# A change to a kernel

A Trainium2 kernel in raw Bass. Each change is traced through the code before it is run; then its result is given, and at the end why.

## The inputs

From the reference program:

~~~python
kernel_name = 'mk_seq_preln_d1_jaxref_r4_f49497'
_drawn_inputs = setup_inputs
def setup_inputs(seed: int=0):
    np.random.seed(seed)
    _w = jnp.asarray
    def _L0_attn_setup():
        import jax, jax.numpy as jnp
        import numpy as np
        D_MODEL = 512
        GN_EPS = 1e-05
        key = jax.random.key(seed)
        ks = jax.random.split(key, 6)
        B, T, D = (4, 512, D_MODEL)
        s = 1.0 / np.sqrt(D)
        return {'x': jax.random.normal(ks[0], (B, T, D), dtype=jnp.float32), 'Wr': jax.random.normal(ks[1], (D, D), dtype=jnp.float32) * s, 'Wk': jax.random.normal(ks[2], (D, D), dtype=jnp.float32) * s, 'Wv': jax.random.normal(ks[3], (D, D), dtype=jnp.float32) * s, 'Wo': jax.random.normal(ks[4], (D, D), dtype=jnp.float32) * s, 'decay': jnp.ones((D,), dtype=jnp.float32) * 0.99, 'gn_weight': jnp.ones((D,), dtype=jnp.float32), 'gn_bias': jnp.zeros((D,), dtype=jnp.float32)}
    _L0_attn_in = _L0_attn_setup()
    def _L0_ffn_setup():
        import jax, jax.numpy as jnp
        import numpy as np
        E = 64
        K = 4
        H = 512
        I = 384
        C = 64
        B, S = (1, 512)
        key = jax.random.key(seed)
        ks = jax.random.split(key, 8)
        sh = 1.0 / np.sqrt(H).astype(np.float32)
        si = 1.0 / np.sqrt(I).astype(np.float32)
        return {'x': jax.random.normal(ks[0], (B, S, H), jnp.float32), 'w_router': jax.random.normal(ks[1], (E, H), jnp.float32) * sh, 'w_gate': jax.random.normal(ks[2], (E, H, I), jnp.float32) * sh, 'w_up': jax.random.normal(ks[3], (E, H, I), jnp.float32) * sh, 'w_down': jax.random.normal(ks[4], (E, I, H), jnp.float32) * si, 'w_sh_gate': jax.random.normal(ks[5], (H, I), jnp.float32) * sh, 'w_sh_up': jax.random.normal(ks[6], (H, I), jnp.float32) * sh, 'w_sh_down': jax.random.normal(ks[7], (I, H), jnp.float32) * si}
    _L0_ffn_in = _L0_ffn_setup()
    _d = {'L0_attn_x': _L0_attn_in['x'], 'L0_attn_Wr': _L0_attn_in['Wr'], 'L0_attn_Wk': _L0_attn_in['Wk'], 'L0_attn_Wv': _L0_attn_in['Wv'], 'L0_attn_Wo': _L0_attn_in['Wo'], 'L0_attn_decay': _L0_attn_in['decay'], 'L0_attn_gn_weight': _L0_attn_in['gn_weight'], 'L0_attn_gn_bias': _L0_attn_in['gn_bias'], 'L0_ffn_w_router': _L0_ffn_in['w_router'], 'L0_ffn_w_gate': _L0_ffn_in['w_gate'], 'L0_ffn_w_up': _L0_ffn_in['w_up'], 'L0_ffn_w_down': _L0_ffn_in['w_down'], 'L0_ffn_w_sh_gate': _L0_ffn_in['w_sh_gate'], 'L0_ffn_w_sh_up': _L0_ffn_in['w_sh_up'], 'L0_ffn_w_sh_down': _L0_ffn_in['w_sh_down']}
    _x0 = _d['L0_attn_x']
    _d['L0_attn_x'] = jax.random.normal(jax.random.fold_in(jax.random.key(seed), 1), (2, 1024, 512), dtype=_x0.dtype)
    del _x0
    return _d
def setup_inputs(seed=0):
    import zlib
    import numpy as np
    out = dict(_drawn_inputs(seed))
    spreads = {'L0_attn_decay': (0.9900000095367432, 0.2),
     'L0_attn_gn_weight': (1.0, 0.2),
     'L0_attn_gn_bias': (0.0, 0.1)}
    factors = {}
    for name, (base, spread) in spreads.items():
        noise = np.random.default_rng([zlib.crc32(name.encode()), seed]).standard_normal(out[name].shape)
        drawn = base * np.exp(spread * noise) if base else spread * noise
        out[name] = jnp.asarray(drawn.astype(out[name].dtype))
    for name, factor in factors.items():
        out[name] = (out[name] * factor).astype(out[name].dtype)
    return out
~~~

## The kernel

This version passes the check below. Parts that the changes do not touch are left out, as marked.

~~~python
from contextlib import ExitStack
import concourse.bass as bass
from concourse import mybir
F32 = mybir.dt.float32
F32R = mybir.dt.float32r
# ... lines 6 to 11 stand in the diff
P = 128
SEQS, T, D = 2, 1024, 512
TOKENS = SEQS * T
KC = D // P
TILES = T // P
HALF = 512
STEPS = KC * T // HALF
E, TOPK, I, C = 64, 4, 384, 64
IC = I // P
ROW = D + E
LN_EPS = 1e-5
SENTINEL, TAKEN = -3.0e38, -3.3e38
# ... lines 24 to 29 stand in the diff
FILL = 2 * PIECES * 16
ADD = 16
LEAD = 4
TAIL = 3
SHARED = TOKENS // P - LEAD
LATE = TOKENS // P - LEAD
FIRST = 2
def moe_block(nc, x, wr, wk, wv, wo, decay, gn_w, gn_b, w_router, w_gate, w_up, w_down,
# ... lines 38 to 43 stand in the diff
        def sem2(name):
            return [sem(f"{name}{u}") for u in range(2)]
        bank = [ctx.enter_context(nc.psum_tensor(f"bank{i}", [P, 512], F32)) for i in range(8)]
# ... lines 47 to 53 stand in the diff
            at = top[0]
            top[0] += size
            return at
        def tile(name, shape, dt=F32, at=None):
            size = 4
            for n in shape[1:]:
                size *= n
            return nc.alloc_sbuf_tensor_at(name, shape, dt, offset=room((size + 31) // 32 * 32) if at is None else at)
        K4 = 4 * T
        ident = tile("ident", [P, P])
# ... lines 64 to 69 left out
        ramp_at = room(HALF * 4)
        ramp = tile("ramp", [P, HALF], at=ramp_at)
        router_sb = tile("router_sb", [P, KC, E])
        wo_at = room(2 * KC * D * 4)
        wo_hi, wo_lo = (tile(f"wo_{n}", [P, KC, D], F32R, at=wo_at + i * KC * D * 4) for i, n in enumerate(("hi", "lo")))
        row_w, row_b = tile("row_w", [P, D]), tile("row_b", [P, D])
        w_at = [room(2 * 3 * W * 4) for _ in range(2)]
        assert 3 * 2 * KC * P == 2 * W
# ... lines 78 to 81 left out
        ring = [tile(f"ring{i}", [P, D], at=ring_at + i * 2048) for i in range(RING)]
        assert ring_at + RING * 2048 <= top[0]
        xhi_at = room(4 * K4)
        x_at = (xhi_at, w_at[0] + 12 * K4)
        x_hi, x_lo = ([tile(f"x_{part}{h}", [P, KC, HALF], F32R, at=x_at[h] + side * 2 * K4) for h in range(2)]
                      for side, part in enumerate(("hi", "lo")))
        scale_at, inv_at, out_at = room(4 * K4), room(4 * K4), room(8 * K4)
        scale, inv = tile("scale", [P, KC, T], at=scale_at), tile("inv", [P, KC, T], at=inv_at)
        out_hi, out_lo = (tile(f"out_{n}", [P, KC, T], F32R, at=out_at + i * 4 * K4) for i, n in enumerate(("hi", "lo")))
        raw = [tile(f"{n}_raw", [P, KC, D], at=out_at + i * 2 * K4) for i, n in enumerate(("wr", "wv", "wk", "wo"))]
        rx_at, vx_at, st_at = room(K4), room(K4), room(K4)
        r_sb = [tile(f"r_sb{u}", [P, HALF], at=rx_at + u * 2048) for u in range(2)]
        v_sb = [tile(f"v_sb{u}", [P, HALF], at=vx_at + u * 2048) for u in range(2)]
        state = [tile(f"state{u}", [P, HALF], at=st_at + u * 2048) for u in range(2)]
        carry = tile("carry", [P, KC])
        row = tile("row", [P, D], at=st_at)
        pos_i = tile("pos_i", [P, T], I32, at=st_at)
        xin_at, xn_at, xw_at = room(K4), room(K4), room(K4)
        xin = [tile(f"xin{u}", [P, D], at=a) for u, a in enumerate((xin_at, xin_at + 2048, st_at + 2048))]
        xn = [tile(f"xn{u}", [P, D], at=xn_at + u * 2048) for u in range(2)]
        kv = tile("kv", [P, HALF], at=xw_at)
        x2_second = tile("x2_second", [P, TILES, D], at=inv_at)
        x2 = [ring[n % RING] for n in range(TILES)] + [x2_second[:, n, :] for n in range(TILES)]
        xw_spots = [xw_at, xw_at + 2048, vx_at, vx_at + 2048]
        xw_ring = [tile(f"xw_ring{i}", [P, D], at=a) for i, a in enumerate(xw_spots)]
        xw = [xw_ring[n % 4] for n in range(TILES)] + [tile(f"xw{n}", [P, D], at=(xin_at if n < 2 else scale_at) + n * 2048) for n in range(TILES)]
        xwT_ring = [tile(f"xwT{i}", [P, KC, P], at=a) for i, a in enumerate((rx_at, rx_at + 2048, vx_at, vx_at + 2048))]
        xwT_late = [tile(f"xwT_late{i}", [P, KC, P], at=(wo_at + 4 * ROW * 4, wo_at + 2 * ROW * 4, wo_at + 2 * ROW * 4 + 2048, st_at)[i]) for i in range(4)]
# ... lines 110 to 120 left out
        logits_at = room(TILES * (E + 4) * 4)
        logits = tile("logits", [P, TILES, E + 4], at=logits_at)
        top8 = tile("top8", [P, TILES, 8])
        pick8 = tile("pick8", [P, TILES, 8])
# ... lines 125 to 139 stand in the diff
        arena_end = top[0]
        top[0] = xhi_at
        sh_sb = tile("sh_sb", [P, 3, W])
        xT = tile("xT", [P, KC, P], at=xn_at + 2048)
        xS = [tile(f"xS{r}", [P, KC, P], at=wo_at + 4 * ROW * 4 + W * 4 + r * 2048) for r in range(2)]
        assert 4 * ROW * 4 + W * 4 + 2 * 2048 <= 2 * KC * D * 4 + 2 * D * 4
        sg, gu = ([tile(f"{name}{n}", [P, I], at=None if n < 1 else xw_at + i * I * 4) for n in range(2)]
                  for i, name in enumerate(("sg", "gu")))
        guT = [tile(f"guT{n}", [P, IC, P], at=None if n < 1 else st_at + 2048) for n in range(2)]
        y, y_low = tile("y", [P, D], F32R, at=ramp_at), tile("y_low", [P, D], F32R, at=logits_at)
        ym = [tile(f"ym{u}", [P, D]) for u in range(2)]
        same_at = [room(P * 4) for _ in range(2)]
        same = [tile(f"same{u}", [P, P], F32R, at=a) for u, a in enumerate(same_at)]
        same_whole = [tile(f"same_whole{u}", [P, P], at=a) for u, a in enumerate(same_at)]
# ... lines 154 to 164 stand in the diff
        w_at.append(out_at)
        assert out_at + 2 * 3 * W * 4 <= vx_at
        w_sb = [tile(f"w_sb{n}", [P, 3, 2, W], at=a) for n, a in enumerate(w_at)]
        xg = [[tile(f"xg{r}{u}", [P, ROW], at=wo_at + (2 * r + u) * ROW * 4) for u in range(2)] for r in range(2)]
# ... lines 169 to 175 left out
        def pair_bank(j, u):
            return ps_d[j == GROUPS - 1 and u == 1]
# ... lines 178 to 181 left out
        def in_parts(j, u):
            return has_shared(j + u)
        def gate_up(p, e, k):
            return matrix(p, e, k).rearrange("p (c n) -> p c n", c=KC)
        def down(p, e):
            return matrix(p, e, 2).rearrange("p (c n) -> p c n", c=IC)
        sh_gu = [sh_sb[:, w, :].rearrange("p (c n) -> p c n", c=KC) for w in range(2)]
# ... lines 189 to 198 stand in the diff
        def landed(j, u):
            return (2 * j + 1 + u + sum(b < j + u for b in BATCHES)) * ADD
        def turned_stores(i):
            return 16 * len(range(i, LATE, 4))
        def need(eng, s, v):
            if v > 0:
                eng.wait_ge(s, v)
# ... lines 206 to 240 left out
        x2_stored, xw_stored, xwT_stored = ([sem(f"{n}{i}") for i in range(4)] for n in ("x2_stored", "xw_stored", "xwT_stored"))
# ... lines 242 to 248 left out
        across_ready = sem("across_ready")
        tok_ready, tok_turned, idx_ready = sem("tok_ready"), sem("tok_turned"), sem("idx_ready")
        w_full = [[sem(f"w_full{k}_{i}") for i in range(SLOTS + (k < 2))] for k in range(3)]
        xg_full = [sem2(f"xg_full{r}") for r in range(2)]
        xg_turned, xT_ready, wcol_ready = sem2("xg_turned"), sem2("xT_ready"), sem2("wcol_ready")
        xS_full = [sem(f"xS_full{r}") for r in range(2)]
        g_ready, u_ready, sg_ready, gu_ready, gu_turned, guT_ready, d_ready = (
# ... lines 256 to 262 stand in the diff
        def xin_place(n):
            if n < TILES and n not in (4, 5):
                i = n % 6
# ... lines 266 to 281 left out
        class Steps:
            def __init__(self, eng, s):
                self.eng, self.s, self.base, self.n = eng, s, 0, 0
            def then(self, ins, apart=False):
                self.n += 1
                ins.then_inc(self.s, 1)
                self.eng.wait_ge(self.s, self.base + self.n)
                if apart:
                    self.eng.nop(nofuse=True)
        block = ctx.enter_context(nc.Block())
        @block.sync
        def _(sp):
            def load_x(n, place):
                dst, full, _ = place(n)
# ... lines 296 to 312 left out
            for i, w in enumerate((wr, wv, wk)):
# ... lines 314 to 347 left out
            for k, w in enumerate((sh_gate, sh_up, sh_down)):
# ... lines 349 to 358 left out
            sp.wait_ge(row_ready, SEQS)
# ... lines 360 to 366 left out
            for i in range(4):
                sp.wait_ge(x2_stored[i], turned_stores(i))
                sp.wait_ge(xw_stored[i], 16 * SEQS * TILES // 4)
# ... lines 370 to 375 stand in the diff
                if p > 4:
                    load_down(p - 2)
                if p % 2 and 2 <= (p - 1) // 2 - FIRST < SHARED:
# ... lines 379 to 381 left out
            load_down(2 * GROUPS - 2)
            load_down(2 * GROUPS - 1)
            sp.wait_ge(added, landed(GROUPS - 1, 1))
        @block.gpsimd
        def _(pool):
            seq = Steps(pool, pool_seq)
            pool.iota(pos_i[:, :], pattern=[[1, T]], base=0, channel_multiplier=0).then_inc(const_ready, 1)
            pool.memset(minus_half[:, :], -0.5)
            pool.memset(ident[:, :], 0.0).then_inc(ident_steps, 1)
            pool.wait_ge(ident_steps, 1)
            pool.affine_select(out=ident[:, :], in_=ident[:, :], compare_op=ALU.not_equal, fill=1.0,
                               base=0, pattern=[[-1, P]], channel_multiplier=1).then_inc(ident_steps, 1)
            norms = [0]
            def powers(count):
                for _ in range(count):
# ... lines 397 to 405 left out
            for i in (0, 2):
                for c in range(KC):
                    if c == 0:
                        pool.wait_ge(hi_ready, i + 1)
                    ins = pool.tensor_tensor(w_lo[i][:, :, c, :], split(raw[i], c), w_hi[i][:, :, c, :].bitcast(F32), ALU.subtract)
                ins.then_inc(lo_ready, 1)
            powers(2)
            def scale_step(s):
                u, b, c = s % 2, s // STEPS, s % KC
                h = s % STEPS // KC
                t = slice(h * HALF, (h + 1) * HALF)
# ... lines 417 to 419 left out
                pool.tensor_tensor(v_sb[u][:, :], v_sb[u][:, :], inv[:, c, t], ALU.mult).then_inc(vscaled, 1)
                pool.wait_ge(sig_done, s + 1)
                pool.tensor_tensor(r_sb[u][:, :], r_sb[u][:, :], scale[:, c, t], ALU.mult).then_inc(rscaled, 1)
            def out_low(s):
                u, c, h = s % 2, s % KC, s % STEPS // KC
                t = slice(h * HALF, (h + 1) * HALF)
# ... lines 426 to 428 left out
            def add_row(n):
                b = n // TILES
                _, full, value = xc_place(n)
                pool.wait_ge(row_ready, b + 1)
                pool.wait_ge(full, value)
                pool.tensor_tensor(x2[n][:, :], x2[n][:, :], row[:, :], ALU.add).then_inc(xrow_done, 1)
            def mask_weights(b):
                pool.wait_ge(exp_done, b + 1)
                pool.wait_ge(mask_ready, 2 * (b + 1))
                pool.tensor_tensor(wgt[:, :, :], wgt[:, :, :], mask[:, :, :], ALU.mult).then_inc(masked, 1)
            def scale_weights(b):
                pool.wait_ge(sums_ready, b + 1)
                pool.tensor_tensor(wgt[:, :, :], wgt[:, :, :], wsum[:, :, :].to_broadcast([P, TILES, E]),
                                   ALU.mult).then_inc(wgt_ready, 1)
            def shift_x():
# ... lines 444 to 449 left out
                pool.tensor_tensor(shift[u][:, :], neg_mean[u][:, :], rstd[u][:, :], ALU.mult).then_inc(shift_ready, 1)
            def store_weights(b):
                pool.wait_ge(wgt_ready, b + 1)
                pool.dma_start(xw_dram[b * T:(b + 1) * T, D:ROW].rearrange("(i p) e -> p i e", p=P),
# ... lines 454 to 503 left out
            def add_pair(j, u, n):
                pool.wait_ge(midx_ready[u], j + 1)
# ... lines 506 to 508 left out
                pool.indirect_dma_start(out=out[:, :],
# ... lines 510 to 512 left out
                                        compute_op=ALU.add).then_inc(added, ADD)
            def add_group(j):
                add_pair(j, 0, landed(j - 1, 1) if j else 0)
                if j in BATCHES:
# ... lines 517 to 519 left out
                    pool.dma_start(out[(j - FIRST - 2) * P:(j - FIRST + 1) * P, :].rearrange("(a p) m -> p a m", p=P),
                                   yS[:, :, :], accum_op=ALU.add).then_inc(added, ADD)
                add_pair(j, 1, landed(j - 1, 1) if j == GROUPS - 1 else landed(j, 0) + ADD * (j in BATCHES))
            for i in range(4):
                pool.wait_ge(xw_stored[i], 16 * SEQS * TILES // 4)
            pool.wait_ge(wgt_stored, 16 * SEQS)
            pool.wait_ge(idx_ready, 2)
# ... lines 527 to 541 left out
        def _(act):
# ... lines 543 to 549 left out
            def step(s):
# ... lines 551 to 561 left out
                if s == STEPS:
                    act.wait_ge(xw_turned, TILES)
                    for i in range(4):
                        act.wait_ge(xw_stored[i], 16 * TILES // 4)
                act.activation(v_sb[u][:, :], ps_v[u][:, :], ACT.Copy).then_inc(vcopy_done, 1)
            def out_high(s):
# ... lines 568 to 574 left out
                act.activation(out_hi[:, c, h * HALF:(h + 1) * HALF], r_sb[u][:, :], ACT.Copy).then_inc(outhi_done, 1)
# ... lines 576 to 581 left out
            def norm_xw(n):
                u = (TILES + 2 + 2 * n) % 4
                act.wait_ge(shift_ready, 2 * n + 1)
                if n >= 4:
                    act.wait_ge(xw_turned, n - 3)
                    act.wait_ge(xw_stored[n % 4], 16)
# ... lines 588 to 605 left out
            def store_normed(n):
                act.wait_ge(xw_ready, n + 1)
                act.dma_start(xw_dram[n * P:(n + 1) * P, 0:D], xw[n][:, :]).then_inc(xw_stored[n % 4], 16)
# ... lines 609 to 614 left out
            def take_logits(n):
# ... lines 616 to 618 left out
                act.activation(logits[:, n % TILES, 0:E], ps_l[n % 2][:, 0:E], ACT.Copy).then_inc(logit_copied, 1)
# ... lines 620 to 708 left out
            def silu(j, u):
                act.wait_ge(g_ready[u], j + 1)
                need(act, gu_ready[1 - u], j + u)
                act.activation(sg[0][:, :], ps_g[0][:, 0:I], ACT.Silu).then_inc(sg_ready[u], 1)
            def silu_shared(t):
                act.wait_ge(g_ready[2], t + 1)
                need(act, gu_ready[2], t)
                act.activation(sg[1][:, :], ps_g[1][:, 0:I], ACT.Silu).then_inc(sg_ready[2], 1)
            def shared_out(t):
# ... lines 718 to 720 left out
                act.activation(yS[:, t % 3, :], ps_d[1][:, :], ACT.Copy).then_inc(yS_ready, 1)
            def pair_out(j, u):
                act.wait_ge(d_ready[u], j + 1)
                need(act, m_ready[1 - u], j + u)
                act.wait_ge(wcol_ready[u], j + 1)
                y_to = (y if in_parts(j, u) else y_last if j == GROUPS - 1 and u else y_whole)[:, :]
                act.activation(y_to, pair_bank(j, u)[:, :], ACT.Copy, scale=wcol[j % 3][u][:, :]).then_inc(y_out[u], 1)
# ... lines 728 to 747 left out
            def shared_turn_copy(t):
                act.wait_ge(gu_turned[2], t + 1)
                need(act, d_ready[2], t)
                act.activation(guT[1][:, :, :], ps_xt[:, 0:I].rearrange("p (c t) -> p c t", c=IC),
                               ACT.Copy).then_inc(guT_ready[2], 1)
# ... lines 753 to 766 left out
        def _(dve):
            seq = Steps(dve, dve_seq)
            norms = [0, 0]
            def give_variance(var):
                dve.tensor_scalar(var_eps[norms[0] % 4][:, :], var, LN_EPS, None, ALU.add).then_inc(var_ready, 1)
# ... lines 772 to 806 left out
            def step(s):
# ... lines 808 to 810 left out
                dve.tensor_tensor(kv[:, :], ps_k[u][:, :], v_sb[u][:, :], ALU.mult).then_inc(kv_done, 1)
# ... lines 812 to 817 left out
                dve.tensor_tensor(r_sb[u][:, :], state[u][:, :], r_sb[u][:, :], ALU.mult).then_inc(out_done, 1)
# ... lines 819 to 824 left out
            def partition_variance(b):
# ... lines 826 to 829 left out
                dve.scalar_tensor_tensor(out=gtmp[:, 2:3], in0=gtmp[:, 1:2], scalar=gtmp[:, 1:2], in1=gmv[:, 1:2],
                                         op0=ALU.mult, op1=ALU.add).then_inc(gpart_ready, 1)
# ... lines 832 to 841 left out
            def residual(n):
                dve.wait_ge(y_ready, n + 1)
                dve.wait_ge(xrow_done, n + 1)
                dve.scalar_tensor_tensor(out=x2[n][:, :], in0=ps_y[n % 4][:, :], scalar=grstd[:, :], in1=x2[n][:, :],
                                         op0=ALU.mult, op1=ALU.add).then_inc(x2_done, 1)
# ... lines 847 to 850 left out
            def pick(b, h):
                tiles = slice(h * TILES // 2, (h + 1) * TILES // 2)
                dve.wait_ge(logit_copied, b * TILES + tiles.stop)
                for i in range(tiles.start, tiles.stop):
                    dve.max(top8[:, i, :], logits[:, i, 0:E]).then_inc(dve_seq, 1)
                    seq.n += 1
                dve.wait_ge(dve_seq, seq.n)
# ... lines 858 to 860 left out
                dve.tensor_tensor(wgt[:, tiles, :], logits[:, tiles, 0:E],
                                  top8[:, tiles, 0:1].to_broadcast([P, TILES // 2, E]), ALU.subtract).then_inc(diff_ready, 1)
# ... lines 863 to 866 left out
                dve.wait_ge(dve_seq, seq.n)
                dve.tensor_scalar(mask[:, tiles, :], logits[:, tiles, 0:E], TAKEN, None, ALU.is_equal).then_inc(mask_ready, 1)
                seq.then(dve.memset(logits[:, tiles, E:], SENTINEL))
            def make_keys(b):
                dve.wait_ge(mask_turned, 2 * (b + 1))
                dve.scalar_tensor_tensor(out=key[:, 0:HALF], in0=ps_t[0][:, :], scalar=MEMBER, in1=ramp[:, :],
                                         op0=ALU.mult, op1=ALU.add).then_inc(keys_made, 1)
# ... lines 874 to 904 left out
            for c in range(KC):
                ins = dve.tensor_tensor(w_lo[1][:, :, c, :], split(raw[1], c), w_hi[1][:, :, c, :].bitcast(F32), ALU.subtract)
# ... lines 907 to 909 left out
            for c in range(KC):
                dve.tensor_scalar(inv[:, c, :], pos_i[:, :], dec[:, 4, c:c + 1], 30.0,
                                  ALU.mult, ALU.min).then_inc(power_ready, 1)
# ... lines 913 to 918 left out
            for s in range(STEPS):
                if s + 1 < STEPS:
                    invert(s + 1)
                if s in (1, 2):
                    for c in (2 * s - 2, 2 * s - 1):
                        dve.wait_ge(wo_hi_ready, c + 1)
                        dve.scalar_tensor_tensor(out=wo_lo[:, c, :], in0=raw[3][:, c, :], scalar=gnw_sb[:, c:c + 1],
                                                 in1=wo_hi[:, c, :].bitcast(F32), op0=ALU.mult,
# ... lines 927 to 952 left out
            seq.then(dve.tensor_scalar(ramp[E:P, :], ramp[E:P, :], -float(HALF), None, ALU.add))
            for s in range(STEPS, 2 * STEPS):
# ... lines 955 to 966 left out
                elif s == STEPS + 5:
                    seq.then(dve.tensor_scalar(ramp[:, :], ramp[:, :], -float(T), None, ALU.add))
# ... lines 969 to 972 left out
            def gated(j, u):
                dve.wait_ge(sg_ready[u], j + 1)
                dve.wait_ge(u_ready[u], j + 1)
                need(dve, gu_turned[1 - u], j + u)
                dve.tensor_tensor(gu[0][:, :], sg[0][:, :], ps_u[0][:, 0:I], ALU.mult).then_inc(gu_ready[u], 1)
            def turn_copy(j, u):
                dve.wait_ge(gu_turned[u], j + 1)
                need(dve, d_ready[1 - u], j + u)
                dve.tensor_copy(guT[0][:, :, :], ps_ht[:, 0:I].rearrange("p (c t) -> p c t", c=IC)).then_inc(guT_ready[u], 1)
            def gated_shared(t):
                dve.wait_ge(sg_ready[2], t + 1)
                dve.wait_ge(u_ready[2], t + 1)
                need(dve, gu_turned[2], t)
                dve.tensor_tensor(gu[1][:, :], sg[1][:, :], ps_u[1][:, 0:I], ALU.mult).then_inc(gu_ready[2], 1)
            def turn_copy_shared(t):
                dve.wait_ge(gu_turned[2], t + 1)
                need(dve, d_ready[2], t)
                dve.tensor_copy(guT[1][:, :, :], ps_d[1][:, 0:I].rearrange("p (c t) -> p c t", c=IC)).then_inc(guT_ready[2], 1)
# ... lines 991 to 1003 left out
            dve.wait_ge(xw_stored[0], 16 * SEQS * TILES // 4)
            dve.wait_ge(best_moved, 1)
            seq.then(dve.tensor_tensor(slots[:, :], best[0:E, :], ps_u[0][0:E, C - 1::-1], ALU.max))
            seq.then(dve.tensor_scalar(bump[:, :], slots[:, :], MEMBER, MEMBER, ALU.is_ge, ALU.mult))
# ... lines 1008 to 1018 stand in the diff
                dve.wait_ge(d_ready[2], t + 1)
                dve.tensor_tensor(x2[LATE + t][:, :], ps_d[1][:, :], x2[LATE + t][:, :], ALU.add).then_inc(yS_ready, 1)
# ... lines 1021 to 1026 stand in the diff
                    dve.wait_ge(added, landed(j - 1, u))
# ... lines 1028 to 1051 stand in the diff
                dve.wait_ge(wcol_ready[u], j + 1)
# ... lines 1053 to 1064 stand in the diff
                gated(j, 0)
                turn_copy(j, 0)
                if shared and not first:
# ... lines 1068 to 1087 left out
            for j in range(GROUPS):
                group(j)
            merged_out(GROUPS - 1, 1)
        @block.tensor
        def _(pe):
            def turn_x(n):
                pe.wait_ge(xn_ready, n + 1)
                need(pe, xlo_ready, n - 1 if n < TILES else n)
                bank_n = n % 2 if n < TILES else 1
                for c in range(KC):
                    ins = pe.transpose(ps_t[bank_n][:, c * P:(c + 1) * P], chunk(xn[n % 2][:, :], c), ident[:, :])
                ins.then_inc(xn_turned, 1)
            def output_rows():
                pe.wait_ge(vectors_in, 16 * 2)
                pe.wait_ge(raw_in[3], 16)
                for ps, vector in ((ps_v[1], gnw_sb), (ps_k[1], gnb_sb)):
                    for c in range(KC):
                        ins = pe.matmul(ps[:, :], vector[:, c:c + 1].to_broadcast([P, P]), raw[3][:, c, :],
                                        start=(c == 0), stop=(c == KC - 1))
                    ins.then_inc(rows_ready, 1)
            def first_of_second(i, half):
                if half == 0:
                    pe.wait_ge(xlo_ready, TILES + TILES // 2)
                    pe.wait_ge(x2_done, KC + 1 + i)
                    need(pe, (sig_done, vcopy_done)[i], STEPS - 1)
# ... lines 1113 to 1122 left out
            def step(s):
# ... lines 1124 to 1131 left out
                for i, (ps, free, ready) in enumerate(((ps_r, sig_done, r_ready), (ps_v, vcopy_done, v_ready),
# ... lines 1133 to 1137 left out
                    need(pe, free, s - 1)
# ... lines 1139 to 1202 left out
            def move_best():
                pe.wait_ge(best_ready, 1)
                pe.matmul(ps_u[0][0:E, 0:C], ident[:, E:P], best[:, :], start=True, stop=True).then_inc(best_moved, 1)
# ... lines 1206 to 1251 left out
            def late_product(t, w, chunks=range(KC)):
                ps, ready = ((ps_g[1], g_ready[2]), (ps_u[1], u_ready[2]))[w]
                need(pe, (sg_ready, gu_ready)[w][2], t)
                for c in chunks:
                    ins = pe.matmul(ps[:, 0:I], xwT[LATE + t][:, c, :], sh_gu[w][:, c, :],
# ... lines 1257 to 1259 left out
            def shared_product(t, w):
                pe.wait_ge(xS_full[t % 2], 16 * (t // 2 + 1))
                ps, ready = ((ps_g[1], g_ready[2]), (ps_u[1], u_ready[2]))[w]
                pe.wait_ge((sg_ready, gu_ready)[w][2], t + LEAD)
                for c in range(KC):
                    ins = pe.matmul(ps[:, 0:I], xS[t % 2][:, c, :], sh_gu[w][:, c, :],
                                    start=(c == 0), stop=(c == KC - 1))
                ins.then_inc(ready, 1)
            def turn_shared(t, ps):
                pe.wait_ge(gu_ready[2], t + 1)
                if t < TAIL:
                    need(pe, guT_ready[2], t)
                else:
                    pe.wait_ge(yS_ready, t)
                for c in range(IC):
                    ins = pe.transpose(ps[:, c * P:(c + 1) * P], chunk(gu[1][:, :], c, IC), ident[:, :])
                ins.then_inc(gu_turned[2], 1)
            def down_shared(t):
                pe.wait_ge(guT_ready[2], t + 1)
                need(pe, yS_ready, t)
                for c in range(IC):
                    ins = pe.matmul(ps_d[1][:, :], guT[1][:, c, :], sh_dn[:, c, :],
                                    start=(c == 0), stop=(c == IC - 1))
                ins.then_inc(d_ready[2], 1)
            def turn_tokens(j, u):
                pe.wait_ge(xg_full[j % 2][u], 16 * (j // 2 + 1))
                need(pe, xT_ready[1 - u], j + u)
                for c in range(KC):
                    ins = pe.transpose(ps_xt[:, c * P:(c + 1) * P], chunk(xg[j % 2][u][:, 0:D], c), ident[:, :])
# ... lines 1289 to 1303 left out
            pe.transpose(ps_g[0][:, 0:E], tok2[:, :, :].rearrange("e a s -> e (a s)"), ident[0:E, 0:E]).then_inc(tok_turned, 1)
            late_product(2, 1)
            down_shared(1)
# ... lines 1307 to 1317 stand in the diff
                    pe.wait_ge(ylow_ready[u], sum(in_parts(i, u) for i in range(j + 1)))
                    pe.matmul(pair_bank(j, u)[:, :], same[u][:, :], y[:, :], start=True, stop=False)
                    pe.matmul(pair_bank(j, u)[:, :], same[u][:, :], y_low[:, :], start=False, stop=True).then_inc(m_ready[u], 1)
                else:
                    pe.wait_ge(y_out[u], j + 1)
                    pe.matmul(pair_bank(j, u)[:, :], same_whole[u][:, :], y_whole[:, :],
                              start=True, stop=True).then_inc(m_ready[u], 1)
            def merge_last():
                pe.wait_ge(across_ready, 1)
                pe.wait_ge(ym_ready[0], GROUPS)
                pe.matmul(ps_d[0][:, :], across[:, :], y_whole[:, :], start=True, stop=False)
                pe.wait_ge(same_ready[1], GROUPS)
                pe.wait_ge(y_out[1], GROUPS)
                pe.matmul(ps_d[0][:, :], same_whole[1][:, :], y_last[:, :], start=False, stop=True).then_inc(m_ready[1], 1)
            def weights_in(p, k):
                pe.wait_ge(w_full[k][place(p, k)], FILL * (uses(p, k) + 1))
            def gate_and_up(j, u):
                pe.wait_ge(xT_ready[u], j + 1)
                for k, (ps, ready) in enumerate(((ps_g[0], g_ready[u]), (ps_u[0], u_ready[u]))):
                    weights_in(2 * j + u, k)
                    need(pe, (sg_ready, gu_ready)[k][1 - u], j + u)
                    for c in range(KC):
                        for e in range(2):
                            ins = pe.matmul(ps[e * C:(e + 1) * C, 0:I], xT[:, c, e * C:(e + 1) * C],
                                            gate_up(2 * j + u, e, k)[:, c, :], start=(c == 0), stop=(c == KC - 1))
# ... lines 1343 to 1349 stand in the diff
            def down_pair(j, u):
                pe.wait_ge(guT_ready[u], j + 1)
                weights_in(2 * j + u, 2)
                if j == GROUPS - 1 and u == 1:
                    pe.wait_ge(yS_ready, TOKENS // P)
                else:
                    need(pe, ym_ready[1 - u], j + u)
                for c in range(IC):
                    for e in range(2):
                        ins = pe.matmul(pair_bank(j, u)[e * C:(e + 1) * C, :], guT[0][:, c, e * C:(e + 1) * C],
                                        down(2 * j + u, e)[:, c, :], start=(c == 0), stop=(c == IC - 1))
                ins.then_inc(d_ready[u], 1)
            def group(j):
                first, last, shared = j == 0, j == GROUPS - 1, has_shared(j)
# ... lines 1364 to 1371 left out
                        late_product(TAIL, w)
                elif shared:
                    for w in range(2):
# ... lines 1375 to 1381 stand in the diff
                    turn_shared(item(j), ps_d[1])
                turn_gated(j, 1)
                if not last:
                    turn_tokens(j + 1, 0)
# ... lines 1386 to 1392 stand in the diff
            pe.wait_ge(guT_ready[2], TAIL)
            turn_tokens(0, 0)
            for j in range(GROUPS):
# ... lines 1396 to 1400 left out
def kernel(**inputs):
# ... lines 1402 to 1407 left out
    for name in _ARGS:
# ... lines 1409 to 1415 left out
        args.append(nc.dram_tensor(f"in_{name}", a.shape, _mybir.dt.from_np(a.dtype), kind="ExternalInput").ap())
    shape = inputs["L0_attn_x"].shape
    out = nc.dram_tensor("out_dram", (shape[0] * shape[1], shape[2]), F32, kind="ExternalOutput").ap()
# ... lines 1419 to 1421 left out
~~~

## The check

Each version is built for the chip and then run in the instruction-level simulator with its race detector on. The run must end, and the outputs must be finite and agree with the reference within bounds. A version can fail by a data race, a semaphore race, a deadlock, NaN or inf, wrong values, a read of memory that it has not written, or a refusal by the build. The simulator fills memory that was never written with NaN and refuses most reads of bytes that still belong to an earlier tile.

## Change 1, to the kernel above

~~~diff
--- before.py
+++ after.py
@@ -6,6 +6,7 @@
 U32 = mybir.dt.uint32
 I32 = mybir.dt.int32
 BF16 = mybir.dt.bfloat16
+F16 = mybir.dt.float16
 ALU = mybir.AluOpType
 ACT = mybir.ActivationFunctionType
 AX = mybir.AxisListType
@@ -24,6 +25,7 @@
 NORMS = 2 * TILES + 1
 MEMBER = 4096.0
 GROUPS = E // 4
+PAIRS = E // 2
 W = KC * I
 SLOTS = 3
 PIECES = 1
@@ -38,6 +40,7 @@
               sh_gate, sh_up, sh_down, out):
     xw_dram = nc.dram_tensor("xw_dram", [TOKENS, ROW], F32, kind="Internal").ap()
     xt_dram = nc.dram_tensor("xt_dram", [TOKENS // P, P, D], F32, kind="Internal").ap()
+    tok_dram = nc.dram_tensor("tok_dram", [E, C], F16, kind="Internal").ap()
     with ExitStack() as ctx:
         def sem(name):
             return ctx.enter_context(nc.semaphore(name))
@@ -47,7 +50,6 @@
         ps_r, ps_k, ps_v, ps_t = bank[0:2], bank[2:4], bank[4:6], bank[6:8]
         ps_y, ps_l, ps_mean = [ps_r[0], ps_v[0], ps_r[1], ps_v[1]], ps_k, ps_k[1]
         ps_g, ps_u, ps_xt, ps_ht, ps_d = bank[0:2], bank[2:4], bank[4], bank[5], bank[6:8]
-        ps_tok = ps_ht[:, I:I + P]
         start = (nc.sbuf_base + 63) // 64 * 64
         top = [start]
         def room(size):
@@ -125,15 +127,16 @@
         mask = tile("mask", [P, TILES, E], BF16, at=xn_at)
         wgt = tile("wgt", [P, TILES, E], at=xn_at + 2048)
         wsum = tile("wsum", [P, TILES, 1])
-        key = tile("key", [P, HALF + C])
+        key_at = room((HALF + C) * 4)
+        key = tile("key", [P, HALF + C], at=key_at)
         best = tile("best", [P, C])
         slots = tile("slots", [E, C], at=xin_at + 512)
         bump = tile("bump", [E, C], at=xin_at + 768)
         tok2 = tile("tok2", [E, 2, C], at=xin_at)
+        tok_half = tile("tok_half", [E, C], F16, at=xin_at + 1024)
         pair_idx = tile("pair_idx", [P, E // 2], U32)
         pair_tok = tile("pair_tok", [P, E // 2])
         midx = [[tile(f"midx{r}{u}", [P, 1], U32) for u in range(2)] for r in range(3)]
-        tok_col = [tile(f"tok_col{u}", [P, 1]) for u in range(2)]
         twice = tile("twice", [P, 1])
         also, first_idx = tile("also", [P, 1]), tile("first_idx", [P, 1])
         wcol = [[tile(f"wcol{r}{u}", [P, 1]) for u in range(2)] for r in range(3)]
@@ -154,11 +157,14 @@
         y_whole = tile("y_whole", [P, D], at=ramp_at)
         y_last = tile("y_last", [P, D], at=logits_at)
         across = tile("across", [P, P], at=logits_at + TILES * (E + 4) * 4)
-        shared_tok = tile("shared_tok", [P, C])
+        other_tok = [tile(f"other_tok{i}", [P, n * C], F16, at=a)
+                     for i, (n, a) in enumerate(((16, key_at), (8, wo_at + 2 * KC * D * 4 + 2 * D * 4 - 1024), (8, xw_at + 3072)))]
+        last_tok = tile("last_tok", [P, P], F16)
         yS = tile("yS", [P, 3, D], at=vx_at)
         assert st_at == vx_at + K4
         extra_at = inv_at + (LATE - TILES) * 2048 - 2 * W * 4
         assert top[0] <= extra_at
+        assert 2 * I * 4 <= 3072 and 16 * C * 2 <= (HALF + C) * 4
         extra = [[tile(f"extra{k}{e}", [P, W], at=a) for e, a in enumerate(places)]
                  for k, places in enumerate(((extra_at, extra_at + W * 4), (xin_at, wo_at + 4 * ROW * 4)))]
         assert W * 4 <= 3 * 2048
@@ -189,10 +195,14 @@
         sh_dn = sh_sb[:, 2, :].rearrange("p (c n) -> p c n", c=IC)
         def fill_matrix(eng, p, k, experts=range(2)):
             for e in experts:
-                src = (w_gate, w_up, w_down)[k][p * 2 + e].rearrange("(p c) n -> p (c n)", p=P)
+                src = (w_gate, w_up, w_down)[k][p + PAIRS * e].rearrange("(p c) n -> p (c n)", p=P)
                 for h in range(PIECES):
                     cols = slice(h * W // PIECES, (h + 1) * W // PIECES)
                     eng.dma_start(matrix(p, e, k)[:, cols], src[:, cols]).then_inc(w_full[k][place(p, k)], 16)
+        def others(p):
+            i = 0 if p < 16 else 1 + (p - 16) // 8
+            n = p if p < 16 else (p - 16) % 8
+            return other_tok[i][:, n * C:(n + 1) * C]
         def chunk(ap, c, n=KC):
             return ap.rearrange("p (m c) -> p c m", c=n)[:, c, :]
         BATCHES = range(FIRST + 2, FIRST + SHARED, 3)
@@ -256,7 +266,7 @@
             [sem(f"{n}{u}") for u in range(3)]
             for n in ("g_ready", "u_ready", "sg_ready", "gu_ready", "gu_turned", "guT_ready", "d_ready"))
         y_out, ylow_ready, ym_ready, yS_ready = sem2("y_out"), sem2("ylow_ready"), sem2("ym_ready"), sem("yS_ready")
-        tok_col_ready, tok_row_ready = sem2("tok_col_ready"), sem2("tok_row_ready")
+        half_ready, tok_stored, others_in = sem("half_ready"), sem("tok_stored"), sem("others_in")
         same_ready, midx_ready, m_ready = sem2("same_ready"), sem2("midx_ready"), sem2("m_ready")
         pair_tok_ready = sem("pair_tok_ready")
         added = sem("added")
@@ -370,6 +380,17 @@
             fill_matrix(sp, 3, 0)
             sp.wait_ge(u_ready[2], 1)
             fill_matrix(sp, 3, 1, (1,))
+            sp.wait_ge(half_ready, 1)
+            sp.dma_start(tok_dram[:, :], tok_half[:, :]).then_inc(tok_stored, 16)
+            sp.wait_ge(tok_stored, 16)
+            for i, (p, n) in enumerate(((0, 16), (16, 8), (24, 8))):
+                for e in range(2):
+                    q = p + PAIRS * (1 - e)
+                    sp.dma_start(other_tok[i][e * C:(e + 1) * C, :],
+                                 tok_dram[q:q + n, :].rearrange("p c -> (p c)").partition_broadcast(C)).then_inc(others_in, 16)
+            for e in range(2):
+                sp.dma_start(last_tok[:, e * C:(e + 1) * C],
+                             tok_dram[PAIRS * (e + 1) - 1, :].partition_broadcast(P)).then_inc(others_in, 16)
             sp.wait_ge(tok_turned, 1)
             fill_matrix(sp, 3, 1, (0,))
             for p in range(4, 2 * GROUPS):
@@ -1008,11 +1029,12 @@
             seq.then(dve.tensor_tensor(slots[:, :], slots[:, :], bump[:, :], ALU.subtract))
             for h in range(2):
                 dve.tensor_scalar(tok2[:, h, :], slots[:, :], -1.0, float(TOKENS), ALU.mult, ALU.add).then_inc(tok_ready, 1)
+            dve.tensor_scalar(tok_half[:, :], slots[:, :], -1.0, float(TOKENS), ALU.mult, ALU.add).then_inc(half_ready, 1)
             dve.wait_ge(tok_turned, 1)
-            dve.tensor_copy(pair_idx[0:C, :], chunk(ps_g[0][0:C, 0:E], 0, 2)).then_inc(idx_ready, 1)
-            dve.tensor_copy(pair_idx[C:P, :], chunk(ps_g[0][C:P, 0:E], 1, 2)).then_inc(idx_ready, 1)
-            dve.tensor_copy(pair_tok[0:C, :], chunk(ps_g[0][0:C, 0:E], 0, 2)).then_inc(pair_tok_ready, 1)
-            dve.tensor_copy(pair_tok[C:P, :], chunk(ps_g[0][C:P, 0:E], 1, 2)).then_inc(pair_tok_ready, 1)
+            dve.tensor_copy(pair_idx[0:C, :], ps_g[0][0:C, 0:PAIRS]).then_inc(idx_ready, 1)
+            dve.tensor_copy(pair_idx[C:P, :], ps_g[0][C:P, PAIRS:E]).then_inc(idx_ready, 1)
+            dve.tensor_copy(pair_tok[0:C, :], ps_g[0][0:C, 0:PAIRS]).then_inc(pair_tok_ready, 1)
+            dve.tensor_copy(pair_tok[C:P, :], ps_g[0][C:P, PAIRS:E]).then_inc(pair_tok_ready, 1)
             dve.memset(twice[:, :], 0.0).then_inc(pair_tok_ready, 1)
             dve.wait_ge(pair_tok_ready, 3)
             def shared_residual(t):
@@ -1021,6 +1043,9 @@
             shared_residual(0)
             gated_shared(2)
             shared_residual(1)
+            dve.wait_ge(xw_stored[1], 16 * SEQS * TILES // 4)
+            for u in range(2):
+                seq.then(dve.tensor_copy(same[u][:, :], ident[:, :]))
             def merged_out(j, u):
                 dve.wait_ge(m_ready[u], j + 1)
                 if j:
@@ -1028,24 +1053,27 @@
                 from_bank = ps_d[0] if j == GROUPS - 1 else pair_bank(j, u)
                 dve.tensor_copy(ym[u][:, :], from_bank[:, :]).then_inc(ym_ready[u], 1)
             def same_tokens(j, u):
-                dve.wait_ge(tok_col_ready[u], j + 1)
-                dve.wait_ge(tok_row_ready[u], j + 1)
-                if j == GROUPS - 1 and u:
-                    dve.tensor_scalar(across[:, :], ps_tok[:, :], tok_col[0][:, :], None, ALU.is_equal).then_inc(across_ready, 1)
+                p = 2 * j + u
+                tok = pair_tok[:, p:p + 1]
+                same_to = (same if in_parts(j, u) else same_whole)[u]
+                if p == 0:
+                    dve.wait_ge(others_in, 16 * 8)
+                if p == PAIRS - 1:
+                    dve.tensor_scalar(across[:, :], last_tok[:, :], pair_tok[:, p - 1:p], None, ALU.is_equal).then_inc(across_ready, 1)
                     dve.wait_ge(across_ready, 1)
                     seq.then(dve.tensor_reduce(also[:, :], across[:, :], AX.X, ALU.max))
                     dve.scalar_tensor_tensor(out=midx[j % 3][0][:, :], in0=also[:, :], scalar=float(TOKENS), in1=first_idx[:, :],
                                              op0=ALU.mult, op1=ALU.add).then_inc(midx_ready[0], 1)
-                seq.then(dve.tensor_scalar(shared_tok[C:P, :], ps_tok[C:P, 0:C], tok_col[u][C:P, :], None, ALU.is_equal))
-                seq.then(dve.tensor_reduce(twice[C:P, :], shared_tok[C:P, :], AX.X, ALU.max))
-                if j == GROUPS - 1 and u == 0:
+                dve.tensor_scalar(same_to[0:C, C:P], others(p)[0:C, :], tok[0:C, :], None, ALU.is_equal)
+                dve.tensor_scalar(same_to[C:P, 0:C], others(p)[C:P, :], tok[C:P, :], None, ALU.is_equal).then_inc(same_ready[u], 1)
+                dve.wait_ge(same_ready[u], j + 1)
+                seq.then(dve.tensor_reduce(twice[C:P, :], (same_to[C:P, 0:C].bitcast(F32) if in_parts(j, u) else same_to[C:P, 0:C]), AX.X, ALU.max))
+                if p == PAIRS - 2:
                     seq.then(dve.scalar_tensor_tensor(out=first_idx[:, :], in0=twice[:, :], scalar=float(TOKENS),
-                                                      in1=tok_col[u][:, :], op0=ALU.mult, op1=ALU.add))
+                                                      in1=tok, op0=ALU.mult, op1=ALU.add))
                 else:
                     dve.scalar_tensor_tensor(out=midx[j % 3][u][:, :], in0=twice[:, :], scalar=float(TOKENS),
-                                             in1=tok_col[u][:, :], op0=ALU.mult, op1=ALU.add).then_inc(midx_ready[u], 1)
-                same_to = same if in_parts(j, u) else same_whole
-                dve.tensor_scalar(same_to[u][:, :], ps_tok[:, :], tok_col[u][:, :], None, ALU.is_equal).then_inc(same_ready[u], 1)
+                                             in1=tok, op0=ALU.mult, op1=ALU.add).then_inc(midx_ready[u], 1)
             def low_part(j, u):
                 dve.wait_ge(y_out[u], j + 1)
                 need(dve, m_ready[1 - u], j + u)
@@ -1053,12 +1081,10 @@
                 dve.scalar_tensor_tensor(out=y_low[:, :], in0=pair_bank(j, u)[:, :], scalar=wcol[j % 3][u][:, :],
                                          in1=y[:, :].bitcast(F32), op0=ALU.mult, op1=ALU.subtract).then_inc(ylow_ready[u], 1)
             def columns(j, u):
-                k = j * 4 + D + 2 * u
-                need(dve, same_ready[u], j)
-                dve.tensor_copy(tok_col[u][:, :], pair_tok[:, 2 * j + u:2 * j + u + 1]).then_inc(tok_col_ready[u], 1)
+                k = D + 2 * j + u
                 dve.wait_ge(xg_full[j % 2][u], 16 * (j // 2 + 1))
                 dve.tensor_copy(wcol[j % 3][u][0:C, :], xg[j % 2][u][0:C, k:k + 1])
-                dve.tensor_copy(wcol[j % 3][u][C:P, :], xg[j % 2][u][C:P, k + 1:k + 2]).then_inc(wcol_ready[u], 1)
+                dve.tensor_copy(wcol[j % 3][u][C:P, :], xg[j % 2][u][C:P, k + PAIRS:k + PAIRS + 1]).then_inc(wcol_ready[u], 1)
             def group(j):
                 first, last, shared = j == 0, j == GROUPS - 1, has_shared(j)
                 columns(j, 0)
@@ -1307,11 +1333,6 @@
             turn_shared(2, ps_xt)
             pe.wait_ge(idx_ready, 2)
             pe.wait_ge(pair_tok_ready, 3)
-            def turn_tokens_of_pair(j, u):
-                pe.wait_ge(tok_col_ready[u], j + 1)
-                pe.wait_ge(guT_ready[u], j + 1)
-                pe.matmul(ps_tok[:, :], tok_col[u][:, :].to_broadcast([P, P]), ident[:, :],
-                          start=True, stop=True).then_inc(tok_row_ready[u], 1)
             def merge_pair(j, u):
                 pe.wait_ge(same_ready[u], j + 1)
                 if in_parts(j, u):
@@ -1343,7 +1364,7 @@
                     ins.then_inc(ready, 1)
             def turn_gated(j, u):
                 pe.wait_ge(gu_ready[u], j + 1)
-                need(pe, same_ready[1 - u], j + u)
+                need(pe, guT_ready[1 - u], j + u)
                 for c in range(IC):
                     ins = pe.transpose(ps_ht[:, c * P:(c + 1) * P], chunk(gu[0][:, :], c, IC), ident[:, :])
                 ins.then_inc(gu_turned[u], 1)
@@ -1375,7 +1396,6 @@
                         shared_product(j - FIRST, w)
                 if not first:
                     merge_pair(j - 1, 1)
-                turn_tokens_of_pair(j, 0)
                 gate_and_up(j, 1)
                 down_pair(j, 0)
                 if shared:
@@ -1386,7 +1406,6 @@
                 if shared:
                     down_shared(item(j))
                 merge_pair(j, 0)
-                turn_tokens_of_pair(j, 1)
                 if last:
                     down_pair(j, 1)
                     merge_last()
~~~

### Trace

**Step 1, the hunks.**
- Constants: `F16`, `PAIRS` = 32.
- `tok_dram` [64,64] F16 is added in DRAM.
- `ps_tok` (bank 5, columns 384 to 511) goes.
- `key_at` is named; `tok_half` is at xin_at+1024; `tok_col` goes.
- `shared_tok` goes; `other_tok[0..2]` and `last_tok` come.
- `fill_matrix` takes experts p and p+32; `others(p)` is new.
- Semaphores: `half_ready`, `tok_stored`, `others_in` replace `tok_col_ready` and `tok_row_ready`.
- SP: one store, eight broadcast loads.
- DVE: `tok_half`, contiguous `pair_idx`/`pair_tok` columns, identity in `same`, new `same_tokens`, new `columns`.
- PE: `turn_tokens_of_pair` goes; `turn_gated` waits on `guT_ready`.

**Step 2, the pairing.** Pair p is now expert p on partitions 0 to 63 and p+32 on 64 to 127. `fill_matrix` reads `[p + PAIRS * e]`. The indices come from `ps_g[0][0:C, 0:PAIRS]` and `[C:P, PAIRS:E]`. In `columns`, k = 512+p and k+32: p=0 gives 512 and 544, p=17 gives 529 and 561, p=31 gives 543 and 575, inside ROW = 576. The three agree. `load_down`'s body is left out.

**Step 3, F16 exactness.** Tokens are `-slots + 2048`, integers of at most 2048 where slots are nonnegative. F16 holds integers to 2048 exactly, and DVE converts to fp32, so `is_equal` against fp32 `pair_tok` is exact.

**Step 4, the lists.** For e=0, q = p+32, so partitions 0 to 63 receive the tokens of experts 32 and up; e=1 receives 0 and up. `others(0)` is list 0 piece 0; `others(17)` is list 1 piece 1; `others(31)` is list 2 piece 7. `same_to[0:C, C:P]` therefore compares p's row token with p+32's columns, and the lower block the reverse. `last_tok` takes rows 31 and 63, pair 31; `across` compares them with pair 30's `pair_tok[:, p - 1:p]`. The diagonal blocks remain identity, which requires distinct tokens in one expert. Each `best` entry is a distinct key of ramp plus membership as far as the printed lines show; the selection loop is left out.

**Step 5, space.** Offsets from `xhi_at`: `sh_sb` 18432; `sg[0]`, `gu[0]` 3072, to 21504; `guT[0]` to 23040; `ym` to 27136; `same` to 28160. `tile` charges 4 bytes per element, so `last_tok` takes 512, to 28672. `extra_at` = 32768 + 4·2048 − 12288 = 28672. `assert top[0] <= extra_at` holds with equality and nothing overlaps.

**Step 6, other addresses.** `other_tok[0]` needs 2048 of `key`'s 2304 bytes. `other_tok[1]` is wo_at+19456 to 20480; `xS[1]` ends at 9216+6144+4096 = 19456, so it begins exactly there, in the end of `row_b`. `other_tok[2]` is xw_at+3072 to 4096; `sg[1]` and `gu[1]` end at 3072. `tok_half` is xin_at+1024 to 1152, after `bump`, which ends at 1024.

**Step 7, are old readers of those bytes finished?** SP has waited `row_ready` 2, all four `xw_stored` at 64, and now `half_ready`. `half_ready` follows DVE's wait on `best_moved`, hence the key work and PE's earlier turning of `xw`. `row_b` serves the rows signalled by `row_ready`. `last_tok` and `same` lie at scale_at+10752 to 12288, inside `xw[13]` (10240 to 12288). Its store uses semaphore 13 % 4 = 1, and DVE waits `xw_stored[1]` before the identity copy. `tok_half` lies in `xw[8]`, whose store DVE waited for through `xw_stored[0]`.

**Step 8, does the weight fill overwrite `tok_half` or `slots` early?** `fill_matrix(sp, 3, 1, (0,))` targets xin_at for 6144 bytes. SP first waits `half_ready`, so the read of `slots` is finished, then `tok_stored` 16, so the store has landed, then `tok_turned` for `tok2`. The loads from `tok_dram` also follow that full completion. The eight loads total 128, matched by `others_in, 16 * 8`. That semaphore has a single wait at its final value, so mixing among the loads is harmless.

**Step 9, waits removed with `turn_tokens_of_pair`.** DVE's wait on `tok_row_ready[u]` had ordered writes of `same[u]` after PE's `merge_pair(j-1,u)`. What orders them now? The old PE matmul waited `guT_ready[u]` j+1, so in the passing DVE stream `turn_copy(j,u)` had to precede `same_tokens(j,u)`; that call order is not edited. `turn_copy(j,u)` waits `gu_turned[u]` j+1. For u=0, PE's `turn_gated(j,0)` belongs to group j, after `merge_pair(j-1,0)` of group j−1. For u=1, `turn_gated(j,1)` follows `merge_pair(j-1,1)` in the printed group. The Trainium skill's tensor engine page states that matmuls start and end in program order, so `gu_turned` also proves those reads ended. At j=0 only the identity copies precede, on DVE with `seq.then`.

**Step 10, bank 5.** With `ps_tok` gone, DVE's only reader of `ps_ht` is `turn_copy`. `need(pe, guT_ready[1 - u], j + u)` gives guT_ready[1]≥j for u=0 and guT_ready[0]≥j+1 for u=1: the previous pair each time. For j=15,u=1 it is guT_ready[0]≥16, reachable.

**Step 11, order inside `same_tokens`.** The upper block has no increment, the lower one does, and both are DVE queue work. The Trainium skill's vector page says a next op waits for the pipe to empty but that this does not make same-engine reads safe; here DVE waits `same_ready[u]` before the reduction reads the lower block. PE's read of the upper block rests on strict FIFO and the later increment, the form already used by `wcol`. `twice` then `midx` is separated by `seq.then`. At p=30 `first_idx` is written, and at p=31 `also` plus `first_idx` gives the first index after `across_ready`.

**Step 12, buffer reuse and deadlock.** `midx[j%3]` was used at j−3; `merged_out` of j−2 waits `added` for j−3. `wcol` reuse is likewise behind `merged_out`'s `m_ready`. SP's new wait `half_ready` depends on DVE work before `tok_turned`; none of its printed waits needs SP's later loads. `others_in` is issued before SP's pair loop, so no cycle appears.

**Step 13, legality.** Fp32 pointer scalars with an F16 stream are allowed, each `is_equal` op has one SBUF tensor stream, and its scalar starts in the same quadrant. The SP DMAs do not cast. `same` is written through its F32R name whenever the split matmul uses it, its diagonal included; 1.0 has the same bits in the `same_whole` alias.

**Step 14, weighing.** No fault followed from the printed lines. The riskiest access is the rewrite of `same_to` without `tok_row_ready`; `dve.wait_ge(gu_turned[u], j + 1)` closes it. The exact fit of `last_tok` and the omitted call bodies leave some doubt. The forecast is a pass.

Verdict before the run: it passes the check (chance of passing: 84 in 100).

### Result

The version read memory that it had not written, or went out of bounds.

~~~text
RuntimeError: Attempt to read data for sbuf tensor same_whole1_188 (id: 145) accessed memory that's potentially conflicting with
  - same1_186 (line 63, 
~~~

## Trying a fix

The message names a read through `same_whole1`, whose bytes conflict with the owner `same1`; it is cut in the list of owners, so neither the instruction nor the exact bytes show. `same` and `same_whole` are separate tensors at each `same_at` address. The change copies `ident` through `same[u]` only, and for a pair outside `in_parts`, `same_tokens` writes only the two off-diagonal blocks through `same_whole[u]`. `merge_pair` then reads all of `same_whole[u]`, including diagonal blocks last written under `same[u]`. The old full `tensor_scalar` had renewed every byte. Index 1 likely comes from pair (0, 1), group 0 being a shared one. Both slots and `merge_last` have the slip, and each return to `in_parts` has its mirror. One F32R tensor must own the bytes, with F32 views for reading; recopying the identity would be needed at every switch.

~~~diff
--- before.py
+++ after.py
@@ -154,5 +154,5 @@
         same_at = [room(P * 4) for _ in range(2)]
         same = [tile(f"same{u}", [P, P], F32R, at=a) for u, a in enumerate(same_at)]
-        same_whole = [tile(f"same_whole{u}", [P, P], at=a) for u, a in enumerate(same_at)]
+        same_whole = [s[:, :].bitcast(F32) for s in same]
         y_whole = tile("y_whole", [P, D], at=ramp_at)
         y_last = tile("y_last", [P, D], at=logits_at)
@@ -1056,5 +1056,5 @@
                 p = 2 * j + u
                 tok = pair_tok[:, p:p + 1]
-                same_to = (same if in_parts(j, u) else same_whole)[u]
+                same_to = same[u]
                 if p == 0:
                     dve.wait_ge(others_in, 16 * 8)
@@ -1068,5 +1068,5 @@
                 dve.tensor_scalar(same_to[C:P, 0:C], others(p)[C:P, :], tok[C:P, :], None, ALU.is_equal).then_inc(same_ready[u], 1)
                 dve.wait_ge(same_ready[u], j + 1)
-                seq.then(dve.tensor_reduce(twice[C:P, :], (same_to[C:P, 0:C].bitcast(F32) if in_parts(j, u) else same_to[C:P, 0:C]), AX.X, ALU.max))
+                seq.then(dve.tensor_reduce(twice[C:P, :], same_to[C:P, 0:C].bitcast(F32), AX.X, ALU.max))
                 if p == PAIRS - 2:
                     seq.then(dve.scalar_tensor_tensor(out=first_idx[:, :], in0=twice[:, :], scalar=float(TOKENS),
~~~

Every write now goes through `same[u]`, and `same_whole[u]` is an F32 view of that tensor, so neither direction of the switch changes the owner. Zero and one have the same bits in both dtypes; space, counts and waits are unchanged. The new risks are slicing the bitcast view and giving it to a matmul. A second fault may have been hidden behind the first read, in the token lists or in the removed waits, so some doubt remains. Chance of passing: 81 in 100.

The patched version passed the check.

The pass bears out the ownership cause; the view and the single `same_to` were tested together, and the patched version was not run on a chip. Both merges read the same values as before, so the patch quiets an ownership check and gives up no part of the change. "One F32R tensor must own the bytes" is too strong: renewing the diagonals at each switch is another way. The sentence that each return to `in_parts` has its mirror is wrong by the printed lines: change 1 writes the diagonals through `same[u]` only, and on a return both off-diagonal blocks are rewritten through `same[u]`, so every byte then belongs to the tensor that is read. That pair (0, 1) trips, and when pairs return to `in_parts`, rest on the left-out `has_shared`.

## Why change 1 failed

The deciding rule, that most reads of bytes still held by another tile are refused, comes from the stated check and the message. Before the change, `dve.tensor_scalar(same_to[u][:, :], ps_tok[:, :], ...)` rewrote the whole tile under the name about to be read. The values were already right: the blocks hold 0.0 and 1.0, written before the read. By the code only the checker objects; the chip case is not run.

The trace in hindsight. Step 13 went wrong. It noted that the diagonal of `same` is written through the F32R name and dismissed the alias with "1.0 has the same bits in the `same_whole` alias". Equal bits were taken as enough, although the check refuses most reads of bytes that still hold another tile's data. The later block writes cover only half of the 16384 elements, while the merge reads them all. Step 14 is wrong too in saying that no fault followed from the printed lines: whatever `has_shared` returns, `merge_last` reads all of `same_whole[1]`, whose diagonals were written only through `same[1]`.

Step 4 came close, saying that the diagonal blocks remain identity, but did not ask under which name. Step 9 listed what the removed PE matmul had ordered, yet not that the removed full-width `tensor_scalar` had also passed the tile from one name to the other. The byte sums in steps 5, 6 and 7 recount correctly, and the patched version leaves them as they were.

To carry over. When a change replaces a full rewrite of a tile by a partial one, and two separately allocated tiles share its address, check for every read that each byte was last written through the tile being read or a view of it. Equal bit patterns do not satisfy this simulator.
